# Causal mask of the transposed scores moved from TensorE to GpSimd, with the Pool schedule and the value-matmul lag reworked

A Trainium2 kernel in raw Bass, reviewed for correctness before it was run.

## The reference

~~~python
import numpy as np
import jax
import jax.numpy as jnp
def _softmax(x, axis=-1):
    return jax.nn.softmax(x, axis=axis)
def _gelu(x):
    return jax.nn.gelu(x, approximate=True)
def _silu(x):
    return jax.nn.silu(x)
def _sigmoid(x):
    return jax.nn.sigmoid(x)
def _layernorm(x, axis=-1, eps=1e-05):
    m = jnp.mean(x, axis=axis, keepdims=True)
    v = jnp.var(x, axis=axis, keepdims=True)
    return (x - m) / jnp.sqrt(v + eps)
def _scatter_add(tgt, idx, src, axis=0):
    return tgt.at[idx].add(src)
def _segment_sum(src, seg, n):
    return jax.ops.segment_sum(src, seg, n)
kernel_name = 'mk_sandwich_d1_jaxref_r4_401f01'
def setup_inputs(seed: int=0):
    np.random.seed(seed)
    _w = jnp.asarray
    def _L0_attn_setup():
        import jax, jax.numpy as jnp
        import numpy as np
        EMBED_DIM = 256
        NUM_HEADS = 16
        HEAD_DIM = EMBED_DIM // NUM_HEADS
        BATCH = 2
        SEQ = 512
        key = jax.random.key(seed)
        ks = jax.random.split(key, 9)
        f16 = jnp.float16
        def w(k):
            return (jax.random.normal(k, (EMBED_DIM, EMBED_DIM), dtype=jnp.float32) * 0.02).astype(f16)
        def b(k):
            return (jax.random.normal(k, (EMBED_DIM,), dtype=jnp.float32) * 0.02).astype(f16)
        hidden = (jax.random.normal(ks[0], (BATCH, SEQ, EMBED_DIM), dtype=jnp.float32) * 0.5).astype(f16)
        return {'hidden_states': hidden, 'wq': w(ks[1]), 'bq': b(ks[2]), 'wk': w(ks[3]), 'bk': b(ks[4]), 'wv': w(ks[5]), 'bv': b(ks[6]), 'wo': w(ks[7]), 'bo': b(ks[8])}
    _L0_attn_in = _L0_attn_setup()
    def _L0_ffn_setup():
        import jax, jax.numpy as jnp
        import numpy as np
        D, F, E, K = (256, 688, 8, 2)
        key = jax.random.key(seed)
        k0, k1, k2, k3, k4 = jax.random.split(key, 5)
        s = 0.02
        x = jax.random.normal(k0, (2, 128, D), jnp.float32)
        Ws = jax.random.normal(k1, (D, E), jnp.float32) * s
        bs = jnp.zeros((E,), jnp.float32)
        Wg = jax.random.normal(k2, (E, D, F), jnp.float32) * s
        Wu = jax.random.normal(k3, (E, D, F), jnp.float32) * s
        Wd = jax.random.normal(k4, (E, F, D), jnp.float32) * s
        return {'x': x, 'Ws': Ws, 'bs': bs, 'Wg': Wg, 'Wu': Wu, 'Wd': Wd}
    _L0_ffn_in = _L0_ffn_setup()
    _d = {'L0_attn_hidden_states': _L0_attn_in['hidden_states'], 'L0_attn_wq': _L0_attn_in['wq'], 'L0_attn_bq': _L0_attn_in['bq'], 'L0_attn_wk': _L0_attn_in['wk'], 'L0_attn_bk': _L0_attn_in['bk'], 'L0_attn_wv': _L0_attn_in['wv'], 'L0_attn_bv': _L0_attn_in['bv'], 'L0_attn_wo': _L0_attn_in['wo'], 'L0_attn_bo': _L0_attn_in['bo'], 'L0_ffn_Ws': _L0_ffn_in['Ws'], 'L0_ffn_bs': _L0_ffn_in['bs'], 'L0_ffn_Wg': _L0_ffn_in['Wg'], 'L0_ffn_Wu': _L0_ffn_in['Wu'], 'L0_ffn_Wd': _L0_ffn_in['Wd']}
    _x0 = _d['L0_attn_hidden_states']
    _d['L0_attn_hidden_states'] = jax.random.normal(jax.random.fold_in(jax.random.key(seed), 1), (8, 512, 256), dtype=_x0.dtype)
    del _x0
    return _d
def reference(L0_attn_hidden_states, L0_attn_wq, L0_attn_bq, L0_attn_wk, L0_attn_bk, L0_attn_wv, L0_attn_bv, L0_attn_wo, L0_attn_bo, L0_ffn_Ws, L0_ffn_bs, L0_ffn_Wg, L0_ffn_Wu, L0_ffn_Wd):
    def _L0_attn_ref(hidden_states, wq, bq, wk, bk, wv, bv, wo, bo):
        import jax, jax.numpy as jnp
        import numpy as np
        EMBED_DIM = 256
        NUM_HEADS = 16
        HEAD_DIM = EMBED_DIM // NUM_HEADS
        BATCH = 2
        SEQ = 512
        B, T, E = hidden_states.shape
        H, D = (NUM_HEADS, HEAD_DIM)
        scaling = jnp.asarray(D ** (-0.5), dtype=hidden_states.dtype)
        def shape_heads(x):
            return x.reshape(B, T, H, D).transpose(0, 2, 1, 3)
        q = shape_heads((hidden_states @ wq.T + bq) * scaling)
        k = shape_heads(hidden_states @ wk.T + bk)
        v = shape_heads(hidden_states @ wv.T + bv)
        scores = jnp.einsum('bhtd,bhsd->bhts', q, k)
        mask = jnp.triu(jnp.full((T, T), -10000.0, dtype=jnp.float32), k=1)
        attn = jax.nn.softmax(scores.astype(jnp.float32) + mask, axis=-1).astype(jnp.float16)
        out = jnp.einsum('bhts,bhsd->bhtd', attn, v)
        out = out.transpose(0, 2, 1, 3).reshape(B, T, E)
        return out @ wo.T + bo
    def _L0_ffn_ref(x, Ws, bs, Wg, Wu, Wd):
        import jax, jax.numpy as jnp
        import numpy as np
        D, F, E, K = (256, 688, 8, 2)
        b, n, d = x.shape
        xt = x.reshape(-1, d)
        logits = xt @ Ws + bs
        topk_w, topk_idx = jax.lax.top_k(logits, K)
        topk_w = jax.nn.softmax(topk_w, axis=-1)
        combine = jnp.sum(jax.nn.one_hot(topk_idx, E, dtype=xt.dtype) * topk_w[..., None], axis=1)
        g = jnp.einsum('td,edf->tef', xt, Wg)
        u = jnp.einsum('td,edf->tef', xt, Wu)
        h = jax.nn.silu(g) * u
        y = jnp.einsum('tef,efd->ted', h, Wd)
        out = jnp.einsum('ted,te->td', y, combine)
        return out.reshape(b, n, d)
    x = L0_attn_hidden_states
    x = x + _layernorm(_L0_attn_ref(_layernorm(x, axis=-1), L0_attn_wq, L0_attn_bq, L0_attn_wk, L0_attn_bk, L0_attn_wv, L0_attn_bv, L0_attn_wo, L0_attn_bo), axis=-1)
    x = x + _layernorm(_L0_ffn_ref(_layernorm(x, axis=-1), L0_ffn_Ws, L0_ffn_bs, L0_ffn_Wg, L0_ffn_Wu, L0_ffn_Wd), axis=-1)
    return x
_drawn_inputs = setup_inputs
def setup_inputs(seed=0):
    import zlib
    import numpy as np
    out = dict(_drawn_inputs(seed))
    spreads = {'L0_ffn_bs': (0.0, 0.1)}
    factors = {}
    for name, (base, spread) in spreads.items():
        noise = np.random.default_rng([zlib.crc32(name.encode()), seed]).standard_normal(out[name].shape)
        drawn = base * np.exp(spread * noise) if base else spread * noise
        out[name] = jnp.asarray(drawn.astype(out[name].dtype))
    for name, factor in factors.items():
        out[name] = (out[name] * factor).astype(out[name].dtype)
    return out
~~~

## The kernel before

This version passed the check below.

Parts that the change does not touch are left out, as marked.

~~~python
from contextlib import ExitStack
import concourse.bass as bass
from concourse import mybir
ALU = mybir.AluOpType
ACT = mybir.ActivationFunctionType
AX = mybir.AxisListType
F32 = mybir.dt.float32
F16 = mybir.dt.float16
BF16 = mybir.dt.bfloat16
U32 = mybir.dt.uint32
P = 128
B, T, D = 8, 512, 256
H, HD = 16, 16
KD = D // P
QT = T // P
G, J = 4, 4
NT = B * QT
E, F = 8, 688
FC = -(-F // P)
FR = F - (FC - 1) * P
UNITS = QT * J
P_AT = [sum(T - P * (n // J) for n in range(i)) for i in range(UNITS + 1)]
P_COLS = P_AT[UNITS]
TOP = 2
TS = 2 * P
REGION = B * T + TS
TILES = (TOP * B * T + E * (TS - 1)) // TS
SPARE_TILES = TILES - TOP * B * T // TS
ROWS = E * REGION + (SPARE_TILES + 1) * TS
GU_UP = (FC - 1) * P
GU_LAST = 2 * GU_UP
GU = GU_LAST + P // 2 + FR
PV_LAG = 3
LN_EPS = 1e-5
LN_EPS16 = 2.0 ** -24 * 168
WSCALE = 256.0
HSCALE = 64.0
MASK = -10000.0
INV_SCALE = float(HD) ** 0.5
def hold(eng, sem, value, spare):
    eng.wait_ge(sem, value)
    eng.sem_inc(spare, 1)
class Chain:
    def __init__(self, eng, sem, spare):
        self.eng, self.sem, self.spare, self.base, self.n = eng, sem, spare, 0, 0
    def link(self, ins):
        ins.then_inc(self.sem, 1)
        self.n += 1
        hold(self.eng, self.sem, self.base + self.n, self.spare)
    def mark(self, ins):
        ins.then_inc(self.sem, 1)
        self.n += 1
    def settle(self):
        hold(self.eng, self.sem, self.base + self.n, self.spare)
    def rebase(self, base):
        self.base, self.n = base, 0
def build(nc, x, wq, wk, wv, wo, bq, bk, bv, bo, ws, bs, wg, wu, wd, out):
    x1_dram = nc.dram_tensor("x1_rows", [NT * P, D], F16).ap()
    xs_dram = nc.dram_tensor("dispatch_rows", [ROWS, D], F16).ap()
    ys_dram = nc.dram_tensor("expert_rows", [TILES * TS, D], F32).ap()
    outer = ExitStack()
    with outer:
        def sb(stack, name, shape, dt):
            return stack.enter_context(nc.sbuf_tensor(name, shape, dt))
        def sem(name):
            return outer.enter_context(nc.semaphore(name))
        spare = sem("spare")
        bank = [outer.enter_context(nc.psum_tensor(f"bank{i}", [P, 512], F32)) for i in range(8)]
        keep = {
            "ident": sb(outer, "ident", [P, P], F16),
            "gu": [sb(outer, f"gu_part{i}", [P, E * KD * GU], F16) for i in range(2)],
            "wd": [sb(outer, f"wd_part{i}", [P, E * FC * D], F16) for i in range(2)],
            "slots": sb(outer, "slots", [P, NT * TOP], U32),
            "weights": sb(outer, "weights", [P, NT * TOP], F32),
            "slot": sb(outer, "slot", [P, QT, TOP], U32),
            "xn2": sb(outer, "xn2", [P, QT, D], F16),
            "scattered": sem("scattered"),
            "fill": sb(outer, "fill", [P, E], F32),
            "first": sb(outer, "first", [P, E], F32),
        }
        attention(nc, sb, sem, spare, bank, keep, x, wq, wk, wv, wo, bq, bk, bv, bo, ws, bs, wg, wu, wd,
                  x1_dram, xs_dram)
        experts(nc, sb, sem, spare, bank, keep, xs_dram, ys_dram)
        combine(nc, sb, sem, spare, keep, x1_dram, ys_dram, out)
    return nc
def scatter_rows(gp, keep, xs_dram):
    for t in range(QT):
        for r in range(TOP):
            gp.indirect_dma_start(
                out=xs_dram[:, :], in_=keep["xn2"][:, t, :], in_offset=None,
                out_offset=bass.IndirectOffsetOnAxis(ap=keep["slot"][:, t, r:r + 1], axis=0),
            ).then_inc(keep["scattered"], 16)
def attention(nc, sb, sem, spare, bank, keep, x, wq, wk, wv, wo, bq, bk, bv, bo, ws, bs, wg, wu, wd,
              x1_dram, xs_dram):
    x_v = x.rearrange("b (t p) d -> b p t d", p=P)
    x1_v = x1_dram.rearrange("(b t p) d -> b p t d", t=QT, p=P)
    ident = keep["ident"]
    stack = ExitStack()
    with stack:
        identf = sb(stack, "identf", [P, P], F32)
        wq_sb = sb(stack, "wq_sb", [P, KD, G, P], F16)
        wk_sb = sb(stack, "wk_sb", [P, KD, G, P], F16)
        wv_sb = sb(stack, "wv_sb", [P, KD, D], F16)
        wo_sb = sb(stack, "wo_sb", [P, KD, D], F16)
        bq16 = sb(stack, "bq16", [P, G], F16)
        bk16 = sb(stack, "bk16", [P, G], F16)
        bq_sb = sb(stack, "bq_sb", [P, G], F32)
        bk_sb = sb(stack, "bk_sb", [P, G], F32)
        bv_sb = sb(stack, "bv_sb", [P, D], F16)
        bo_sb = sb(stack, "bo_sb", [P, D], F16)
        ws_f = sb(stack, "ws_f", [P, KD, E], F32)
        ws_r = sb(stack, "ws_r", [P, KD, E], F32)
        ws_part = sb(stack, "ws_part", [P, KD, 3, E], BF16)
        bs_sb = sb(stack, "bs_sb", [P, E], F32)
        mask_qk = sb(stack, "mask_qk", [P, P], F16)
        mask_kq = sb(stack, "mask_kq", [P, P], F16)
        before = sb(stack, "before", [P, P], F16)
        ones = sb(stack, "ones", [P, P], F16)
        power = sb(stack, "power", [P, 2, QT], F32)
        wscale = sb(stack, "wscale", [P, 1], F32)
        iota8 = sb(stack, "iota8", [P, E], F32)
        x_sb = sb(stack, "x_sb", [P, QT, D], F16)
        xr_sb = sb(stack, "xr_sb", [P, QT, D], F16)
        xn = sb(stack, "xn", [P, QT, D], F16)
        xnT = sb(stack, "xnT", [P, KD, T], F16)
        qT = sb(stack, "qT", [P, G, T], F16)
        kT = sb(stack, "kT", [P, G, T], F16)
        va = sb(stack, "va", [P, G, QT, J, 32], F16)
        v16 = sb(stack, "v16", [P, QT, J * HD], F16)
        nmax = sb(stack, "nmax", [P, 2, QT, P], F16)
        pT = sb(stack, "pT", [P, P_COLS], F16)
        ov = sb(stack, "ov", [P, T], F32)
        rden = sb(stack, "rden", [P, QT, J], F32)
# ... lines 134 to 159 left out
        S_BANK, ST_BANK = (bank[0], bank[1]), (bank[2], bank[3])
        PV_BANK, Q_BANK, K_BANK, M_BANK = bank[4], bank[5], bank[6], bank[7]
        M16 = M_BANK[:, :].bitcast(F16)
        LOGITS = K_BANK[:, 0:QT * E].rearrange("p (t e) -> p t e", t=QT)
        RANKS = K_BANK[:, 64:64 + QT * E].rearrange("p (t e) -> p t e", t=QT)
        TOTAL = K_BANK[:, 128:128 + E]
# ... lines 166 to 187 left out
        s_max = sem("s_max")
        st_mm = sem("st_mm")
        p_ready = sem("p_ready")
        pv_mm = sem("pv_mm")
        ov_out = sem("ov_out")
# ... lines 193 to 197 left out
        y_out = sem("y_out")
        x1_ready = sem("x1_ready")
        xn2_ready = sem("xn2_ready")
        x1_out = sem("x1_out")
        xn2T_mm = sem("xn2T_mm")
        xn2T_out = sem("xn2T_out")
        logit_mm = sem("logit_mm")
        logit_out = sem("logit_out")
        both_ready = sem("both_ready")
        dif_ready = sem("dif_ready")
        e1_ready = sem("e1_ready")
        rank_mm = sem("rank_mm")
        rank_out = sem("rank_out")
        slot_ready = sem("slot_ready")
        xn2_free = sem("xn2_free")
        zeros_out = sem("zeros_out")
        dve_chain = sem("dve_chain")
        ws_chain = sem("ws_chain")
        v16_ready = sem("v16_ready")
        y16_ready = sem("y16_ready")
        g_in = sem("g_in")
        d_in = sem("d_in")
        u_in = sem("u_in")
        hi_ready = sem("hi_ready")
        mul_ready = sem("mul_ready")
        lo_ready = sem("lo_ready")
        AT_TRANSPOSE_O, AT_MAXIMA, AT_PROJECT_OUT, AT_NEXT_T, AT_RANKS = 7, 9, 5, 13, 11
        AT_NEXT_NORM = ((0, 2), (0, 3), (0, 4), (0, 10))
        AT_FINISH = ((1, 6), (1, 7), (1, 9), (1, 10), (1, 11), (1, 12), (2, 1), (2, 2), (2, 3), (2, 4), (2, 5), (2, 10))
        AT_ROUTE = ((3, 4), (3, 5), (3, 6), (3, 7), (3, 9), (3, 10))
        AT_SLOTS = ((3, 12), (3, 13), (3, 14), (3, 15))
        STEPS = 16
        LAST = G * (B - 1)
        def places(b, which, part):
            if which == 1:
                return ((keep["wd"][part][:, bass.ds(b * (FC * D), FC * D)], st_d[:, :]),)
            dst = keep["gu"][part][:, bass.ds(b * (KD * GU), KD * GU)].rearrange("p (k c) -> p k c", k=KD)
            src = st_gu[:, :].rearrange("p (k f) -> p k f", k=KD)
            at, last_at = (0, GU_LAST) if which == 0 else (GU_UP, GU_LAST + P // 2)
            return ((dst[:, :, at:at + GU_UP], src[:, :, 0:GU_UP]), (dst[:, :, last_at:last_at + FR], src[:, :, GU_UP:F]))
        def q_uses(grp, in_last):
            return 5 + 2 * grp if not in_last else 5 + 2 * LAST + (grp - LAST)
        with nc.Block() as block:
            @block.sync
            def _(sp):
                def load_x(dst, b, signal):
# ... lines 244 to 247 left out
                def load_d(e):
                    sp.dma_start(st_d[:, 0:(FC - 1) * D].rearrange("p (c d) -> p c d", c=FC - 1),
                                 wd[e, 0:(FC - 1) * P, :].rearrange("(c p) d -> p c d", p=P)).then_inc(d_in, 16)
                    sp.dma_start(st_d[0:FR, (FC - 1) * D:FC * D], wd[e, (FC - 1) * P:F, :]).then_inc(d_in, 16)
                def batch(b, first, in_last, more_x):
                    hold(sp, lo_ready, 3 * b + 1, spare)
                    load_gu(wu, b, u_in)
                    if not first:
                        hold(sp, x1_ready, b, spare)
                        sp.dma_start(x1_v[b - 1, :, :, :], x1[:, :, :]).then_inc(x1_out, 16)
                    load_x(xr_sb, b, xr_in)
# ... lines 259 to 281 left out
                sp.dma_start(xs_dram[E * REGION:, :].rearrange("(p r) d -> p (r d)", p=P),
                             pT[:, 0:(SPARE_TILES + 1) * TS * D // P]).then_inc(zeros_out, 16)
                batch(0, True, False, True)
                with sp.Fori(1, B - 2) as b:
                    batch(b, False, False, True)
                batch(B - 2, False, False, False)
                batch(B - 1, False, True, False)
                sp.wait_ge(x1_ready, B)
                sp.dma_start(x1_v[B - 1, :, :, :], x1[:, :, :]).then_inc(x1_out, 16)
# ... lines 291 to 293 left out
            def _(pool):
                gp = nc.gpsimd
                ch = Chain(pool, pool_const, spare)
                ch.link(gp.memset(power[:, 0, :], 0.5))
                ch.link(gp.memset(power[:, 1, :], -1.0))
                ch.link(gp.memset(wscale[:, :], WSCALE))
                ch.link(gp.memset(ones[:, :], 1.0))
                ch.link(gp.iota(iota8[:, :], [[1, E]], base=0, channel_multiplier=0,
                                allow_small_or_imprecise_dtypes=True))
                ch.link(gp.iota(keep["fill"][:, :], [[REGION, E]], base=0, channel_multiplier=0,
                                allow_small_or_imprecise_dtypes=True))
                ch.link(gp.iota(keep["first"][:, :], [[REGION, E]], base=0, channel_multiplier=0,
                                allow_small_or_imprecise_dtypes=True))
                for part in keep["gu"]:
                    ch.link(gp.memset(part[:, :].rearrange("p (r c) -> p r c", c=GU)[:, :, GU_LAST + FR:GU_LAST + P // 2],
                                      0.0))
                for m in (ident, identf):
                    ch.link(gp.memset(m[:, :], 0.0))
                    ch.link(gp.affine_select(out=m[:, :], in_=m[:, :], compare_op=ALU.not_equal, fill=1.0,
                                             base=0, pattern=[[-1, P]], channel_multiplier=1))
                ch.link(gp.memset(before[:, :], 0.0))
                ch.link(gp.affine_select(out=before[:, :], in_=before[:, :], compare_op=ALU.is_ge, fill=1.0,
                                         base=0, pattern=[[-1, P]], channel_multiplier=1))
                for m, row_is_query in ((mask_qk, 1), (mask_kq, -1)):
                    ch.link(gp.memset(m[:, :], 0.0))
                    ch.link(gp.affine_select(out=m[:, :], in_=m[:, :], compare_op=ALU.is_ge,
                                             fill=MASK * INV_SCALE, base=0, pattern=[[-row_is_query, P]],
                                             channel_multiplier=row_is_query))
                for g in range(G):
                    ch.link(gp.memset(va[:, g, :, :, HD:32], 0.0))
                    last = gp.memset(va[:, g, :, :, HD:HD + 1], 1.0)
                    if g < G - 1:
                        ch.link(last)
                last.then_inc(const_ready, 1)
                def rsqrt(n):
                    hold(pool, var_ready, n + 1, spare)
                    gp.tensor_scalar(veps[:, :], mv[:, :, 1], LN_EPS16, None, ALU.add).then_inc(veps_ready, 1)
                    pool.wait_ge(veps_ready, n + 1)
                    gp.tensor_tensor(std[:, :], veps[:, :], power[:, 0, :], ALU.pow).then_inc(std_ready, 1)
                    pool.wait_ge(std_ready, n + 1)
                    gp.tensor_tensor(rstd[:, :], std[:, :], power[:, 1, :], ALU.pow).then_inc(rstd_ready, 1)
                def rest(b, which):
                    stage, n, count = (st_gu, st_d, st_gu)[which], (KD * F, FC * D, KD * F)[which], 3 * b + which
                    pool.wait_ge(hi_ready, count + 1)
                    gp.tensor_tensor(stage[:, :], stage[:, :], wscale[:, 0:1].broadcast_to([P, n]),
                                     ALU.mult).then_inc(mul_ready, 1)
                    hold(pool, mul_ready, count + 1, spare)
                    for (dst, src), (high, _) in zip(places(b, which, 1), places(b, which, 0)):
                        last = gp.tensor_tensor(dst, src, high, ALU.subtract)
                    last.then_inc(lo_ready, 1)
                def scatter(b):
                    hold(pool, slot_ready, b + 1, spare)
                    scatter_rows(gp, keep, xs_dram)
                    pool.wait_ge(keep["scattered"], 16 * TOP * QT * (b + 1))
                    pool.sem_inc(xn2_free, 1)
                def batch(b, first, in_last, more_x):
                    rest(b, 0)
                    if not first:
                        rsqrt(3 * b - (1 if in_last else 0))
                        rsqrt(3 * b + 1 - (1 if in_last else 0))
                    rest(b, 1)
                    rest(b, 2)
                    if more_x:
                        rsqrt(3 * b + 2)
                    if not first:
                        scatter(b - 1)
                pool.sem_inc(xn2_free, 1)
                rsqrt(0)
                rsqrt(1)
                batch(0, True, False, True)
                with pool.Fori(1, B - 2) as b:
                    batch(b, False, False, True)
                batch(B - 2, False, False, False)
                batch(B - 1, False, True, False)
                rsqrt(3 * B - 2)
                rsqrt(3 * B - 1)
            @block.scalar
            def _(act):
                sc = nc.scalar
                act.wait_ge(w_in, 16 * 10)
                sc.activation(bq_sb[:, :], bq16[:, :], ACT.Copy).then_inc(bias_ready, 1)
                sc.activation(bk_sb[:, :], bk16[:, :], ACT.Copy).then_inc(bias_ready, 1)
                act.wait_ge(bias_ready, 2)
                m16 = M16.rearrange("p (k t) -> p k t", k=KD)
                def take_xnT(b):
                    act.wait_ge(xnT_mm, b + 1)
                    sc.activation(xnT[:, :, :], m16, ACT.Copy).then_inc(xnT_ready, 1)
                def take_q(use, g):
                    act.wait_ge(q_mm, use + 1)
                    sc.activation(qT[:, g, :], Q_BANK[:, :], ACT.Identity, bias=bq_sb[:, g:g + 1]).then_inc(q_out, 1)
                def take_q_max(use, g):
                    act.wait_ge(q_mm, use + 1)
                    sc.activation(qT[:, g, :], Q_BANK[:, :], ACT.Copy).then_inc(q_out, 1)
                def take_ov(grp):
                    act.wait_ge(pv_mm, UNITS * (grp + 2))
                    act.wait_ge(ot_mm, grp + 1)
                    sc.activation(ov[:, :], PV_BANK[:, :], ACT.Copy).then_inc(ov_out, 1)
                def part(b, which):
                    signal, amount = ((g_in, 16), (d_in, 32), (u_in, 16))[which]
                    act.wait_ge(signal, amount * b + amount)
                    for dst, src in places(b, which, 0):
                        last = sc.activation(dst, src, ACT.Copy, scale=WSCALE)
                    last.then_inc(hi_ready, 1)
# ... lines 397 to 402 left out
                def weight(b):
                    act.wait_ge(dif_ready, b + 1)
                    sc.activation(e1[:, :], dif[:, :], ACT.Exp).then_inc(e1_ready, 1)
                def batch(b, first, in_last):
                    for g in range(G):
                        grp = G * b + g
                        for i in range(UNITS):
                            n = T - P * (i // J)
                            act.wait_ge(st_mm, UNITS * grp + i + 1)
                            act.wait_ge(pv_mm, UNITS * grp + i + 1)
                            sc.activation(pT[:, P_AT[i]:P_AT[i + 1]], ST_BANK[i % 2][:, 0:n], ACT.Exp,
                                          scale=1.0 / INV_SCALE).then_inc(p_ready, 1)
                            if i == AT_MAXIMA + 2 and not (in_last and g == G - 1):
                                take_q_max(q_uses(grp, in_last), (g + 1) % G)
# ... lines 417 to 443 left out
            def _(dve):
# ... lines 445 to 447 left out
                v.memset(st_d[:, (FC - 1) * D:FC * D], 0.0).then_inc(zero_ready, 1)
                v.memset(pT[:, :], 0.0).then_inc(zero_ready, 1)
                v.memset(nmax[:, 0, :, :], 0.0).then_inc(p_ready, 2)
                v.memset(nmax[:, 1, :, :], 0.0).then_inc(pv_mm, UNITS)
                dve.sem_inc(ot_mm, 1)
                def norm_stats(src):
# ... lines 454 to 472 left out
                def take_k(grp, g):
                    dve.wait_ge(k_mm, grp + 1)
                    v.tensor_scalar(kT[:, g, :], K_BANK[:, :], bk_sb[:, g:g + 1], None, ALU.add).then_inc(k_out, 1)
                def take_v(grp, g):
                    dve.wait_ge(v_mm, grp + 1)
# ... lines 478 to 485 left out
                def maxima(grp, g, i):
                    qt, col = i // J, 32 * (i % J) + HD
                    dve.wait_ge(s_mm, UNITS * grp + i + 1)
                    v.reduce_max(nmax[:, g % 2, qt, col:col + 1], S_BANK[i % 2][:, 0:P * (qt + 1)], AX.X,
                                 negate=True).then_inc(s_max, 1)
                def take_att(grp, g):
                    dve.wait_ge(ot_mm, grp + 2)
# ... lines 493 to 514 left out
                def finish(b, n, at):
# ... lines 516 to 539 left out
                    elif at == 11:
                        dve.wait_ge(xn2_free, b + 1)
                        norm_scale(xn2, n + 1).then_inc(xn2_ready, 1)
                def route(b, at):
                    if at == 0:
# ... lines 545 to 571 left out
                def slots(b, at):
# ... lines 573 to 579 left out
                    elif at == 1:
                        ch.settle()
                        v.tensor_tensor(keep["fill"][:, :], keep["fill"][:, :], TOTAL, ALU.add).then_inc(rank_out, 1)
                        v.reciprocal(wts[:, :, 0], den[:, :])
                        for r in range(TOP):
# ... lines 585 to 592 left out
                    elif at == 3:
                        ch.settle()
                        v.tensor_copy(slot[:, :, :], slotf[:, :, :]).then_inc(slot_ready, 1)
                        v.tensor_copy(keep["slots"][:, at_b], slotf[:, :, :].rearrange("p t r -> p (t r)"))
                        v.tensor_copy(keep["weights"][:, at_b], wts[:, :, :].rearrange("p t r -> p (t r)"))
                def next_norm(b, n, at, first=False):
                    if at == 0:
                        dve.wait_ge(x_in, 16 * b + 16)
# ... lines 601 to 605 left out
                    elif at == 3:
                        if not first:
                            dve.wait_ge(xnT_mm, b)
                        norm_scale(xn, n).then_inc(xn_ready, 1)
                def batch(b, first, in_last):
                    for g in range(G):
                        grp = G * b + g
# ... lines 613 to 636 left out
                for g in range(G - 1):
                    take_k(g, g)
                    take_v(g, g)
                dve.wait_ge(pv_mm, UNITS)
                for i in range(UNITS):
                    maxima(0, 0, i)
# ... lines 643 to 667 left out
            def _(pe):
                mm = nc.tensor.matmul
                def transpose4(src, signal):
                    for k in range(KD):
                        for t in range(QT):
                            last = nc.tensor.transpose(M16[:, T * k + P * t:T * k + P * (t + 1)],
                                                       src[:, t, P * k:P * (k + 1)], ident[:, :])
                    last.then_inc(signal, 1)
                def project_q(g):
                    for k in range(KD):
                        last = mm(Q_BANK[:, :], wq_sb[:, k, g, :], xnT[:, k, :], start=(k == 0), stop=(k == KD - 1))
                    last.then_inc(q_mm, 1)
                def project_k(g):
                    for k in range(KD):
                        last = mm(K_BANK[:, :], wk_sb[:, k, g, :], xnT[:, k, :], start=(k == 0), stop=(k == KD - 1))
                    last.then_inc(k_mm, 1)
                def project_v(g):
                    for t in range(QT):
                        for k in range(KD):
                            last = mm(M_BANK[:, 64 * t:64 * (t + 1)], xnT[:, k, P * t:P * (t + 1)],
                                      wv_sb[:, k, 64 * g:64 * (g + 1)], start=(k == 0), stop=(k == KD - 1))
                    last.then_inc(v_mm, 1)
                def scores_qk(g, i):
                    qt, r = i // J, 32 * (i % J)
                    n = P * (qt + 1)
                    out = S_BANK[i % 2]
                    mm(out[:, 0:n], qT[r:r + 32, g, P * qt:P * (qt + 1)], kT[r:r + 32, g, 0:n],
                       start=True, stop=False)
                    mm(out[:, n - P:n], ident[:, :], mask_qk[:, :], start=False, stop=True).then_inc(s_mm, 1)
                def scores_kq(g, i):
                    kt, r = i // J, 32 * (i % J)
                    out = ST_BANK[i % 2]
                    mm(out[:, 0:T - P * kt], kT[r:r + 32, g, P * kt:P * (kt + 1)], qT[r:r + 32, g, P * kt:T],
                       start=True, stop=False)
                    mm(out[:, 0:P], ident[:, :], mask_kq[:, :], start=False, stop=True).then_inc(st_mm, 1)
                def add_maxima(g):
                    mm(Q_BANK[:, :], ident[:, :], qT[:, g, :], start=True, stop=False)
                    for t in range(QT):
                        last = mm(Q_BANK[:, P * t:P * (t + 1)], nmax[:, g % 2, t, :], ident[:, :],
                                  start=False, stop=(t == QT - 1))
                    last.then_inc(q_mm, 1)
                def values(grp, g, i):
                    kt, j = i // J, i % J
                    pe.wait_ge(p_ready, UNITS * grp + i + 3)
                    mm(PV_BANK[32 * j:32 * j + 32, P * kt:T], va[:, g, kt, j, :], pT[:, P_AT[i]:P_AT[i + 1]],
                       start=(kt == 0), stop=(kt == QT - 1), tile_position=(0, 32 * j)).then_inc(pv_mm, 1)
                def transpose_o(grp):
                    pe.wait_ge(ov_out, grp + 1)
                    for t in range(QT):
                        last = nc.tensor.transpose(M_BANK[:, P * t:P * (t + 1)], ov[:, P * t:P * (t + 1)],
                                                   identf[:, :])
                    last.then_inc(ot_mm, 1)
                def project_out(b):
                    pe.wait_ge(attT_out, b + 1)
                    for t in range(QT):
                        for k in range(KD):
                            last = mm((Q_BANK, K_BANK)[t // 2][:, D * (t % 2):D * (t % 2 + 1)],
                                      attT[:, k, P * t:P * (t + 1)], wo_sb[:, k, :],
                                      start=(k == 0), stop=(k == KD - 1))
                        if t % 2:
                            last.then_inc(y_mm, 1)
                def logits(b):
                    pe.wait_ge(xn2T_out, b + 1)
                    for t in range(QT):
                        for s in range(3 * KD):
                            last = mm(LOGITS[:, t, :], attT[:, s // 3, P * t:P * (t + 1)], ws_part[:, s // 3, s % 3, :],
                                      start=(s == 0), stop=(s == 3 * KD - 1))
                    last.then_inc(logit_mm, 1)
                def ranks(b):
                    pe.wait_ge(both_ready, b + 1)
                    for t in range(QT):
                        for s in range(t + 1):
                            mm(RANKS[:, t, :], (before if s == t else ones)[:, :], both[:, s, :],
                               start=(s == 0), stop=(s == t))
                    for s in range(QT):
                        last = mm(TOTAL, ones[:, :], both[:, s, :], start=(s == 0), stop=(s == QT - 1))
                    last.then_inc(rank_mm, 1)
                def batch(b, first, in_last):
                    for g in range(G):
                        grp = G * b + g
                        ahead = not (in_last and g >= 2)
                        pe.wait_ge(q_out, 4 + 2 * grp if not (in_last and g) else q_uses(grp, True))
                        if ahead:
                            pe.wait_ge(k_out, grp + 3)
                        for i in range(UNITS):
                            pe.wait_ge(p_ready, UNITS * grp + i + 1)
                            scores_kq(g, i)
                            if ahead:
                                pe.wait_ge(s_max, UNITS * (grp + 2) + i - 1)
                                scores_qk((g + 2) % G, i)
                            if i == PV_LAG and not (first and g == 0):
# ... lines 759 to 788 left out
                            if i == AT_PROJECT_OUT and g == 1 and not first:
                                pe.wait_ge(q_out, q_uses(grp, in_last))
                                pe.wait_ge(k_out, grp + 4 if not in_last else G * B)
                                project_out(b - 1)
                            if i == AT_MAXIMA and not (in_last and g == G - 1):
                                if g == 1 and not first:
                                    pe.wait_ge(y_out, 2 * b - 1)
                                pe.wait_ge(s_max, UNITS * (grp + 2))
                                pe.wait_ge(q_out, q_uses(grp, in_last))
                                add_maxima((g + 1) % G)
# ... lines 799 to 805 left out
                        if not in_last:
                            if g == 0:
                                pe.wait_ge(xnT_ready, b + 2)
                            pe.wait_ge(q_out, q_uses(grp, False) + 1)
                            project_q(g)
                            pe.wait_ge(k_out, grp + 4)
# ... lines 812 to 849 left out
                first_scores(0)
                pe.wait_ge(s_max, UNITS)
                add_maxima(0)
                first_projections(G - 1, G)
# ... lines 854 to 868 left out
def experts(nc, sb, sem, spare, bank, keep, xs_dram, ys_dram):
    NTILE = TILES
    PAIRS = (NTILE - 1) // 2
    TAIL = [(i // 2, i % 2) for i in range(2 * PAIRS, NTILE)]
    TT = TS // P
    CP = FC // 2
    M_MAX = B * T // TS
    ident, gu_part, wd_part = keep["ident"], keep["gu"], keep["wd"]
    stack = ExitStack()
    with stack:
# ... lines 879 to 904 left out
        G_BANK, U_BANK, Y_BANK = bank[0:3], bank[3:6], bank[6:8]
# ... lines 906 to 930 left out
        with nc.Block() as block:
            @block.sync
            def _(sp):
                def load(h, j):
                    row = sp.value_load(table[0:1, 0, bass.ds(2 * h + j, 1)], min_val=0, max_val=ROWS - TS)
                    sp.dma_start(xin[j][:, :, :], rows_of(xs_dram, row)).then_inc(xin_in[j], 16)
                def store(h, j):
                    hold(sp, y_ready, 2 * h + j + 2, spare)
# ... lines 939 to 943 left out
                for e in range(E):
                    row = sp.value_load(fill_u[0:1, e:e + 1], min_val=0, max_val=ROWS - TS)
                    sp.dma_start(xs_dram[bass.ds(row, TS), :].rearrange("(p r) d -> p (r d)", p=P),
                                 zeros[:, :]).then_inc(padded, 16)
                sp.wait_ge(table_ready, 1)
                sp.wait_ge(padded, 16 * E)
                sp.wait_ge(keep["scattered"], 16 * TOP * QT * B)
                for j in range(2):
                    load(0, j)
                with sp.Fori(0, (NTILE - 2) // 2) as h:
                    for j in range(2):
                        hold(sp, xT_mm, 2 * h + j + 1, spare)
                        load(h + 1, j)
                        store(h, j)
                for i in range((NTILE - 2) // 2 * 2, NTILE):
                    if i + 2 < NTILE:
                        sp.wait_ge(xT_mm, i + 1)
                        load(i // 2 + 1, i % 2)
                    store(i // 2, i % 2)
                for j in range(2):
                    sp.wait_ge(ys_out[j], 16 * ((NTILE - j + 1) // 2) + 16)
            @block.gpsimd
            def _(pool):
                gp = nc.gpsimd
                any_f = dict(allow_small_or_imprecise_dtypes=True)
                gp.iota(iota_m[:, :], [[TS, M_MAX]], base=0, channel_multiplier=0, **any_f).then_inc(consts, 1)
                gp.iota(iota_i[:, :], [[1, NTILE]], base=0, channel_multiplier=0, **any_f).then_inc(consts, 1)
                gp.memset(one8[:, :], 1.0).then_inc(consts, 1)
                gp.memset(zeros[:, :], 0.0).then_inc(consts, 1)
                scatter_rows(gp, keep, xs_dram)
            @block.scalar
            def _(act):
                sc = nc.scalar
                def take_xT(i, j):
                    act.wait_ge(xT_mm, i + 1)
                    sc.activation(xT[j][:, :, :], XT16.rearrange("p (k t) -> p k t", k=KD), ACT.Copy
                                  ).then_inc(xT_ready, 1)
                def tile(i, j, is_last):
                    for c in range(CP):
                        act.wait_ge(up_mm, CP * i + c + 1)
                        for rows, cols, gate, _ in blocks(c):
                            last = sc.activation(act_g[rows, c, cols], gate, ACT.Silu,
                                                 scale=1.0 / WSCALE)
                        last.then_inc(silu_ready, 1)
                        act.wait_ge(hid_ready, CP * i + c + 1)
# ... lines 989 to 994 left out
                take_xT(0, 0)
                with act.Fori(0, PAIRS) as h:
                    for j in range(2):
                        tile(2 * h + j, j, False)
                for h, j in TAIL:
                    tile(2 * h + j, j, 2 * h + j == NTILE - 1)
            @block.vector
            def _(dve):
                v = nc.vector
                dve.sem_inc(y_ready, 1)
                ch = Chain(dve, plan, spare)
                v.tensor_copy(fill_u[:, :], keep["fill"][:, :]).then_inc(pad_ready, 1)
                dve.wait_ge(consts, 4)
                ch.link(v.tensor_tensor(count[:, :], keep["fill"][:, :], keep["first"][:, :], ALU.subtract))
# ... lines 1009 to 1113 left out
def combine(nc, sb, sem, spare, keep, x1_dram, ys_dram, out):
    TT = 2
    N = NT // TT
    W = TT * TOP
# ... lines 1118 to 1120 left out
    with stack:
# ... lines 1122 to 1144 left out
        with nc.Block() as block:
# ... lines 1146 to 1164 left out
            @block.gpsimd
            def _(pool):
                gp = nc.gpsimd
                gp.memset(eps[:, :], LN_EPS).then_inc(eps_ready, 1)
                with pool.Fori(0, N // 2) as h:
                    for j in range(2):
                        n = 2 * h + j
                        hold(pool, sum_ready, n + 1, spare)
                        gp.tensor_copy(idx[j][:, :], keep["slots"][:, bass.ds(n * W, W)]).then_inc(idx_ready, 1)
                        hold(pool, idx_ready, n + 1, spare)
                        for w in range(W):
# ... lines 1176 to 1223 left out
_OUT = ("out_0", (B, T, D), "float32")
def kernel(**inputs):
# ... lines 1226 to 1229 left out
    def by_head(w):
# ... lines 1231 to 1233 left out
        return np.ascontiguousarray(r.reshape(KD, P, G, P).transpose(1, 0, 2, 3))
    def bias_by_head(b, fill):
        r = np.zeros((G, J, 32), b.dtype)
        r[..., :HD] = b.reshape(G, J, HD)
# ... lines 1238 to 1251 left out
    args = [nc.dram_tensor(k, v.shape, mybir.dt.from_np(v.dtype), kind="ExternalInput").ap()
            for k, v in arrays.items()]
    out = nc.dram_tensor(_OUT[0], _OUT[1], mybir.dt.from_np(np.dtype(_OUT[2])), kind="ExternalOutput").ap()
# ... lines 1255 to 1258 left out
~~~

## The change

The change removes the second matmul of `scores_kq`, which added `mask_kq`. GpSimd instead zeroes the lower triangle (query before key) of each diagonal block of `pT` after the exponential, four heads at a time, and signals `cut_ready`. Pool's other work (the rsqrt steps, the weight split and the row scatter in three parts) is spread between these cuts, so that no single item holds up the value matmuls for long. `PV_LAG` grows from 3 to 9 to cover the extra hop through Pool.

~~~diff
--- before.py
+++ after.py
@@ -29,9 +29,9 @@
 ROWS = E * REGION + (SPARE_TILES + 1) * TS
 GU_UP = (FC - 1) * P
 GU_LAST = 2 * GU_UP
 GU = GU_LAST + P // 2 + FR
-PV_LAG = 3
+PV_LAG = 9
 LN_EPS = 1e-5
 LN_EPS16 = 2.0 ** -24 * 168
 WSCALE = 256.0
 HSCALE = 64.0
@@ -82,15 +82,16 @@
                   x1_dram, xs_dram)
         experts(nc, sb, sem, spare, bank, keep, xs_dram, ys_dram)
         combine(nc, sb, sem, spare, keep, x1_dram, ys_dram, out)
     return nc
-def scatter_rows(gp, keep, xs_dram):
-    for t in range(QT):
-        for r in range(TOP):
-            gp.indirect_dma_start(
-                out=xs_dram[:, :], in_=keep["xn2"][:, t, :], in_offset=None,
-                out_offset=bass.IndirectOffsetOnAxis(ap=keep["slot"][:, t, r:r + 1], axis=0),
-            ).then_inc(keep["scattered"], 16)
+def scatter_rows(gp, keep, xs_dram, part, parts):
+    n = TOP * QT
+    for i in range(part * n // parts, (part + 1) * n // parts):
+        t, r = i // TOP, i % TOP
+        gp.indirect_dma_start(
+            out=xs_dram[:, :], in_=keep["xn2"][:, t, :], in_offset=None,
+            out_offset=bass.IndirectOffsetOnAxis(ap=keep["slot"][:, t, r:r + 1], axis=0),
+        ).then_inc(keep["scattered"], 16)
 def attention(nc, sb, sem, spare, bank, keep, x, wq, wk, wv, wo, bq, bk, bv, bo, ws, bs, wg, wu, wd,
               x1_dram, xs_dram):
     x_v = x.rearrange("b (t p) d -> b p t d", p=P)
     x1_v = x1_dram.rearrange("(b t p) d -> b p t d", t=QT, p=P)
@@ -112,9 +113,8 @@
         ws_r = sb(stack, "ws_r", [P, KD, E], F32)
         ws_part = sb(stack, "ws_part", [P, KD, 3, E], BF16)
         bs_sb = sb(stack, "bs_sb", [P, E], F32)
         mask_qk = sb(stack, "mask_qk", [P, P], F16)
-        mask_kq = sb(stack, "mask_kq", [P, P], F16)
         before = sb(stack, "before", [P, P], F16)
         ones = sb(stack, "ones", [P, P], F16)
         power = sb(stack, "power", [P, 2, QT], F32)
         wscale = sb(stack, "wscale", [P, 1], F32)
@@ -209,8 +209,9 @@
         rank_mm = sem("rank_mm")
         rank_out = sem("rank_out")
         slot_ready = sem("slot_ready")
         xn2_free = sem("xn2_free")
+        cut_ready = sem("cut_ready")
         zeros_out = sem("zeros_out")
         dve_chain = sem("dve_chain")
         ws_chain = sem("ws_chain")
         v16_ready = sem("v16_ready")
@@ -224,8 +225,9 @@
         AT_TRANSPOSE_O, AT_MAXIMA, AT_PROJECT_OUT, AT_NEXT_T, AT_RANKS = 7, 9, 5, 13, 11
         AT_NEXT_NORM = ((0, 2), (0, 3), (0, 4), (0, 10))
         AT_FINISH = ((1, 6), (1, 7), (1, 9), (1, 10), (1, 11), (1, 12), (2, 1), (2, 2), (2, 3), (2, 4), (2, 5), (2, 10))
         AT_ROUTE = ((3, 4), (3, 5), (3, 6), (3, 7), (3, 9), (3, 10))
+        AT_SCATTER = ((0, 3), (1, 0), (1, 1))
         AT_SLOTS = ((3, 12), (3, 13), (3, 14), (3, 15))
         STEPS = 16
         LAST = G * (B - 1)
         def places(b, which, part):
@@ -313,13 +315,11 @@
                                              base=0, pattern=[[-1, P]], channel_multiplier=1))
                 ch.link(gp.memset(before[:, :], 0.0))
                 ch.link(gp.affine_select(out=before[:, :], in_=before[:, :], compare_op=ALU.is_ge, fill=1.0,
                                          base=0, pattern=[[-1, P]], channel_multiplier=1))
-                for m, row_is_query in ((mask_qk, 1), (mask_kq, -1)):
-                    ch.link(gp.memset(m[:, :], 0.0))
-                    ch.link(gp.affine_select(out=m[:, :], in_=m[:, :], compare_op=ALU.is_ge,
-                                             fill=MASK * INV_SCALE, base=0, pattern=[[-row_is_query, P]],
-                                             channel_multiplier=row_is_query))
+                ch.link(gp.memset(mask_qk[:, :], 0.0))
+                ch.link(gp.affine_select(out=mask_qk[:, :], in_=mask_qk[:, :], compare_op=ALU.is_ge,
+                                         fill=MASK * INV_SCALE, base=0, pattern=[[-1, P]], channel_multiplier=1))
                 for g in range(G):
                     ch.link(gp.memset(va[:, g, :, :, HD:32], 0.0))
                     last = gp.memset(va[:, g, :, :, HD:HD + 1], 1.0)
                     if g < G - 1:
@@ -331,42 +331,65 @@
                     pool.wait_ge(veps_ready, n + 1)
                     gp.tensor_tensor(std[:, :], veps[:, :], power[:, 0, :], ALU.pow).then_inc(std_ready, 1)
                     pool.wait_ge(std_ready, n + 1)
                     gp.tensor_tensor(rstd[:, :], std[:, :], power[:, 1, :], ALU.pow).then_inc(rstd_ready, 1)
-                def rest(b, which):
+                def scale_stage(b, which):
                     stage, n, count = (st_gu, st_d, st_gu)[which], (KD * F, FC * D, KD * F)[which], 3 * b + which
                     pool.wait_ge(hi_ready, count + 1)
                     gp.tensor_tensor(stage[:, :], stage[:, :], wscale[:, 0:1].broadcast_to([P, n]),
                                      ALU.mult).then_inc(mul_ready, 1)
-                    hold(pool, mul_ready, count + 1, spare)
+                def rest(b, which):
+                    hold(pool, mul_ready, 3 * b + which + 1, spare)
                     for (dst, src), (high, _) in zip(places(b, which, 1), places(b, which, 0)):
                         last = gp.tensor_tensor(dst, src, high, ALU.subtract)
                     last.then_inc(lo_ready, 1)
-                def scatter(b):
-                    hold(pool, slot_ready, b + 1, spare)
-                    scatter_rows(gp, keep, xs_dram)
-                    pool.wait_ge(keep["scattered"], 16 * TOP * QT * (b + 1))
-                    pool.sem_inc(xn2_free, 1)
-                def batch(b, first, in_last, more_x):
-                    rest(b, 0)
-                    if not first:
-                        rsqrt(3 * b - (1 if in_last else 0))
-                        rsqrt(3 * b + 1 - (1 if in_last else 0))
-                    rest(b, 1)
-                    rest(b, 2)
-                    if more_x:
-                        rsqrt(3 * b + 2)
-                    if not first:
-                        scatter(b - 1)
+                def cut(grp, kt):
+                    hold(pool, p_ready, UNITS * grp + J * (kt + 1) + 2, spare)
+                    diagonal = pT[:, P_AT[J * kt]:P_AT[J * (kt + 1)]].rearrange("p (j n) -> p j n", j=J)[:, :, 0:P]
+                    gp.affine_select(out=diagonal, in_=diagonal, compare_op=ALU.is_ge, fill=0.0, base=0,
+                                     pattern=[[0, J], [1, P]], channel_multiplier=-1).then_inc(cut_ready, 1)
+                def batch(b, first, in_last, scattering):
+                    for g in range(G):
+                        for kt in range(QT):
+                            cut(G * b + g, kt)
+                            at = (g, kt)
+                            if at == (0, 0) and not in_last:
+                                rsqrt(1 if first else 3 * b - 1)
+                            if at == (0, 1):
+                                scale_stage(b, 0)
+                            if at == (0, 2):
+                                rest(b, 0)
+                            if at == (0, 3) and scattering:
+                                hold(pool, slot_ready, b - 1, spare)
+                            if at in AT_SCATTER and scattering:
+                                scatter_rows(gp, keep, xs_dram, AT_SCATTER.index(at), len(AT_SCATTER))
+                            if at == (1, 2) and not first:
+                                rsqrt(3 * b - (1 if in_last else 0))
+                            if at == (1, 3):
+                                if scattering:
+                                    pool.wait_ge(keep["scattered"], 16 * TOP * QT * (b - 1))
+                                    pool.sem_inc(xn2_free, 1)
+                                scale_stage(b, 1)
+                            if at == (2, 0):
+                                rest(b, 1)
+                            if at == (2, 1) and not first:
+                                rsqrt(3 * b + 1 - (1 if in_last else 0))
+                            if at == (2, 2):
+                                scale_stage(b, 2)
+                            if at == (2, 3):
+                                rest(b, 2)
                 pool.sem_inc(xn2_free, 1)
                 rsqrt(0)
-                rsqrt(1)
-                batch(0, True, False, True)
-                with pool.Fori(1, B - 2) as b:
+                batch(0, True, False, False)
+                batch(1, False, False, False)
+                with pool.Fori(2, B - 1) as b:
                     batch(b, False, False, True)
-                batch(B - 2, False, False, False)
-                batch(B - 1, False, True, False)
+                batch(B - 1, False, True, True)
+                hold(pool, slot_ready, B - 1, spare)
+                scatter_rows(gp, keep, xs_dram, 0, 1)
                 rsqrt(3 * B - 2)
+                pool.wait_ge(keep["scattered"], 16 * TOP * QT * (B - 1))
+                pool.sem_inc(xn2_free, 1)
                 rsqrt(3 * B - 1)
             @block.scalar
             def _(act):
                 sc = nc.scalar
@@ -697,19 +720,19 @@
                 def scores_kq(g, i):
                     kt, r = i // J, 32 * (i % J)
                     out = ST_BANK[i % 2]
                     mm(out[:, 0:T - P * kt], kT[r:r + 32, g, P * kt:P * (kt + 1)], qT[r:r + 32, g, P * kt:T],
-                       start=True, stop=False)
-                    mm(out[:, 0:P], ident[:, :], mask_kq[:, :], start=False, stop=True).then_inc(st_mm, 1)
+                       start=True, stop=True).then_inc(st_mm, 1)
                 def add_maxima(g):
                     mm(Q_BANK[:, :], ident[:, :], qT[:, g, :], start=True, stop=False)
                     for t in range(QT):
                         last = mm(Q_BANK[:, P * t:P * (t + 1)], nmax[:, g % 2, t, :], ident[:, :],
                                   start=False, stop=(t == QT - 1))
                     last.then_inc(q_mm, 1)
                 def values(grp, g, i):
                     kt, j = i // J, i % J
-                    pe.wait_ge(p_ready, UNITS * grp + i + 3)
+                    if j == 0:
+                        pe.wait_ge(cut_ready, QT * grp + kt + 1)
                     mm(PV_BANK[32 * j:32 * j + 32, P * kt:T], va[:, g, kt, j, :], pT[:, P_AT[i]:P_AT[i + 1]],
                        start=(kt == 0), stop=(kt == QT - 1), tile_position=(0, 32 * j)).then_inc(pv_mm, 1)
                 def transpose_o(grp):
                     pe.wait_ge(ov_out, grp + 1)
@@ -969,9 +992,9 @@
                 gp.iota(iota_m[:, :], [[TS, M_MAX]], base=0, channel_multiplier=0, **any_f).then_inc(consts, 1)
                 gp.iota(iota_i[:, :], [[1, NTILE]], base=0, channel_multiplier=0, **any_f).then_inc(consts, 1)
                 gp.memset(one8[:, :], 1.0).then_inc(consts, 1)
                 gp.memset(zeros[:, :], 0.0).then_inc(consts, 1)
-                scatter_rows(gp, keep, xs_dram)
+                scatter_rows(gp, keep, xs_dram, 0, 1)
             @block.scalar
             def _(act):
                 sc = nc.scalar
                 def take_xT(i, j):
~~~

## The check

The check is the build for the chip, then a run in the instruction-level simulator with its race detector on. The run must end, and the outputs must be finite and agree with the reference within bounds. The ways it can end:

A. it passes
B. a data race: two accesses to the same memory (SBUF, PSUM or DRAM) that nothing orders, a PSUM bank conflict among them
C. a semaphore race: a wait that different increments can meet, or an increment or clear that is not ordered with a wait and can change what the wait sees
D. deadlock or hang: instructions wait on each other for ever, whether the build finds the cycle, the simulator stops, or the run times out
E. NaN or inf turns up in an output or on the way
F. wrong values: finite, but they differ from the reference by more than the check allows
G. a read of memory that was never written or still holds another tile's data, or an access out of bounds
H. the build refuses the kernel: no space, an operand or instruction that the hardware rules do not allow, or a check of the builder such as low-precision accumulation
I. the chip stops the program with an error

## The review, before the run

**pT.** ACT writes it, Pool edits it in place and PE reads it.
- `cut` waits for `p_ready >= UNITS*grp + J*(kt+1) + 2`. The semaphore starts at 2 and gains one per exponential, so units 0 to 4kt+3 of the group are done.
- `values` waits for `cut_ready >= QT*grp + kt + 1` at `j == 0`. Pool adds one per cut, four per group. Heads 1 to 3 follow in PE program order. The off-diagonal columns are ordered through Pool's own wait.
- The next exponential on a unit waits for `pv_mm >= UNITS*grp + i + 1`, which is the previous group's value matmul on that unit. That matmul already follows the cut.

**Mask geometry.** `P_AT` gives four chunks of equal width T − 128·kt, so `(j n)` splits evenly and `[:, :, 0:P]` is the diagonal block. The kept condition is n − p >= 0, query not before key, as in the old `mask_kq`. `mask_qk` keeps its pattern and multiplier.

**Numerics.** Unmasked entries now go through Exp. Raw scores have a spread near 0.4 before the 0.25 scale, so fp16 cannot overflow. The select replaces values rather than multiplying. The denominator comes from the ones column of `va`, after the cut.

**PSUM.** The scores matmul is now `start=True, stop=True`, a complete group. `PV_BANK` reuse is still guarded at `i == PV_LAG`. GpSimd may not touch PSUM (the Trainium skill, "PSUM — Partial Sum Buffer"), and `pT` is in SBUF.

**rsqrt numbering, B = 8.** The order is 0; 1; 2,3,4; …; 17,18,19; 20,21; 22,23. It is contiguous and matches the old sequence. `rsqrt(3b-1)` in batch b pairs with the next-batch norm, which PE needs by its `xnT_ready, b + 2` wait.

**Scatter.**
- The parts cover 0–2, 2–5 and 5–8, which is all eight DMAs.
- Batch b scatters b−2 after `slot_ready >= b-1`. It then waits for 128·(b−1), the exact total.
- `xn2_free` is 1 + (b−1) = b at (1,3) of batch b. The `finish` wait at (2,10) needs b.
- After the loop, batch 6 is scattered and `xn2_free` reaches 8 before `rsqrt(23)`. The experts phase issues the last eight DMAs, for 1024 in total.
- That same wait protects `slot`.

**Weight split.** `scale_stage` and `rest` keep the order 0, 1, 2, so `mul_ready` and `lo_ready` count as before. A cut between them touches only `pT`.

**Deadlock, the main risk.** PE now depends on Pool's whole program order. With lag 9, PE meets cut 0 at i = 9 and cut 1 at i = 13. Cuts 2 and 3 come with values 8 and 12, which fall after step 15.
- `rsqrt(3b-1)` needs DVE work around (0,4). `rsqrt(3b)` needs work by (1,12), since the gap before (2,1) looks like the rsqrt allowance. `rsqrt(3b+1)` needs about (2,5). All are reachable before PE needs the following cut.
- `scale_stage(b,0)` stands before cut (0,2), so ACT's `part(b,0)` must lie in group 0. `part(b,2)` likewise must lie no later than group 2. Those calls are in lines not shown. The Pool positions in groups 0, 1 and 2 fit one part per group.
- The last nine value matmuls must be flushed before the next group begins. If they ran into the next group instead, `values(grp-1, 15)` would fall at i = 8. `AT_TRANSPOSE_O = 7` would then wait on `ov_out` first, and PE would hang. `project_v(g)` for the next batch, right after the loop, lets `va[:, g]` be rewritten, which favours a flush inside the group.
- `take_ov` in ACT had to stand at i <= 3 before. A fixed position stays valid. One derived from `PV_LAG` could fall past step 7 and block.

The least trusted place is the link between `PV_LAG = 9`, the unchanged `AT_TRANSPOSE_O = 7` and the unseen ACT positions. The visible counts all close, and the rest of the rescheduling is consistent with them.

**Build.** A two-level `pattern` with a zero step is ordinary, the dtypes match, and no visible use of `mask_kq` remains.

Chances: A 73%, B 5%, C 2%, D 14%, E 1%, F 2%, G 1%, H 2%, I 0%.

Forecast: A

## The result

The version passed the check.

## Why

The version before passed, so the parts that did not change start from a working base. What needs explaining is the new Pool step between ACT and PE, the Pool order around it, and the later scatter.

**The hand-over of `pT`.** ACT writes, Pool edits in place, PE reads.
- `p_ready` starts at 2 and gains one per exponential. The wait in `cut` on `UNITS * grp + J * (kt + 1) + 2` therefore covers units 0 to 4kt+3 of the group. Without the `+ 2`, the last two of the four units could still be in flight under the select.
- `pe.wait_ge(cut_ready, QT * grp + kt + 1)` waits for the cut of that same `kt`. With `+ kt` alone, PE could read unmasked weights.
- The next exponential into a unit waits on `pv_mm`, whose matching value matmul came after the cut.

**The mask itself.** Partition is key and column is query. `pattern=[[0, J], [1, P]], channel_multiplier=-1` keeps query minus key at zero or above, for four heads at once. The signs are those of the old `mask_kq`. The row maximum still comes from the masked `scores_qk`, so a future score can exceed it; by the estimated spread of this data only slightly, which was not measured. The select replaces the value, and the ones column of `va` sums after it.

**Pool order against PE.** In code order `cut` (0,0) comes before `rsqrt(3 * b - 1)`. If `values` runs `PV_LAG` steps behind the scores, as the guard at `i == PV_LAG` suggests (the call is in lines left out), PE needs cut 0 first at step 0 + 9 = 9 and cut 1 at 4 + 9 = 13. By `AT_NEXT_NORM` the DVE work behind that rsqrt sits at steps 2 and 3, which PE then reaches without any cut of the group. Placing the rsqrt before cut (0,0) would leave less room; whether that still runs is not run.

**Norm numbers.** For B = 8 Pool issues 0; 1; then 2, 3, 4 in batch 1, up to 17, 18, 19 in batch 6; 20, 21 in batch 7; and 22, 23 at the end. None is skipped or repeated.

**Scatter.** In batch b the rows of b−2 go out in parts 0–2, 2–5 and 5–8.
- The wait for `16 * TOP * QT * (b - 1)` equals what has been issued: 128 in batch 2, 768 in batch 7. A wait on `b` instead would never be met.
- `xn2_free` then stands at b, which is what `finish` needs in that batch. It reaches 8 before `rsqrt(3 * B - 1)`.
- DVE passes that wait before it rewrites `slot` in group 3.
- The experts phase adds the last eight DMAs, which bring `scattered` to 1024.

**Weight split.** `scale_stage` and `rest` still alternate in the order 0, 1, 2. The `mul_ready` wait moved into `rest` with the same value.

**Not settled.** ACT's `part` and `take_ov` positions, the step at which PE calls `values` and the flush of the last value matmuls stand in lines left out. The pass shows that they do not block, not where they are. How much slack lag 9 leaves is not run.

## On a chip

The pass says little of timing on a chip: GpSimd is now on the path between the exponential and the value matmul, and the Trainium skill's "SBUF — State Buffer" page says that GpSimd and some VectorE instructions exclude each other on a shared port pair. By the semaphores in the code this would cost time rather than change values; no chip run is shown.

## The review in hindsight

The forecast was right. What decided it was counting each new wait against its producers: `p_ready` with its starting 2, `cut_ready` per `kt`, `scattered` at 128·(b−1), `xn2_free` at b, and the rsqrt numbers 0 to 23.

The deadlock paragraph also set the rsqrt and `scale_stage` waits against the cuts that follow them; it did not place the `slot_ready` and `scattered` waits that way. It put cut 0 at step 9 and cut 1 at step 13, with the other two after step 15.

Some steps of the review were inference: that `values` runs `PV_LAG` steps behind the scores, that the guard at `i == PV_LAG` protects `PV_BANK`, that the last nine value matmuls are flushed inside the group, that ACT's parts fit one per group, and that a gap in `AT_FINISH` is the rsqrt allowance. They depend on lines left out. The review left 14% on D, and the pass is consistent with all of them without showing any of them.

## What to carry to other kernels

When a step between two engines moves to a third engine, check three orders: producer to the new engine, new engine to consumer, and consumer back to the next producer. Include the starting value of every semaphore in the count.

The new engine's whole program order now stands in front of the consumer. For each of its other waits, find the consumer step that first needs the item behind it, and check that the wait can be met before that step.

When work moves to a later trip, recompute its cumulative totals for the first, a middle and the last trip, and for the tail after the loop.
